# A change to a kernel

A Trainium2 kernel in raw Bass. Each change is traced through the code before it is run; then its result is given, and at the end why.

## The inputs

The reference program's inputs, by name, type and shape:

~~~text
L0_attn_x: float32 [2, 2048, 256]
L0_attn_Wq: float32 [256, 2048]
L0_attn_Wk: float32 [256, 2048]
L0_attn_Wv: float32 [256, 2048]
L0_attn_Wo: float32 [2048, 256]
L0_attn_betas: float32 [1, 16, 1, 128]
L0_ffn_gate_w: float32 [32, 256]
L0_ffn_gate_bias: float32 [32]
L0_ffn_w1: float32 [32, 256, 128]
L0_ffn_w2: float32 [32, 128, 256]
L0_ffn_w3: float32 [32, 256, 128]
L0_ffn_shared_gate: float32 [256, 256]
L0_ffn_shared_up: float32 [256, 256]
L0_ffn_shared_down: float32 [256, 256]
~~~

## The kernel

This version passes the check below. Parts that the changes do not touch are left out, as marked.

~~~python
import math
import concourse.bass as bass
from concourse import mybir
from contextlib import ExitStack
fp32 = mybir.dt.float32
fp32r = mybir.dt.float32r
u32 = mybir.dt.uint32
i32 = mybir.dt.int32
ALU = mybir.AluOpType
ACT = mybir.ActivationFunctionType
AX = mybir.AxisListType
B, S, D = 2, 2048, 256
H, DK = 16, 128
SEG = 64
BLK = 2 * SEG
NBLK = S // BLK
NC = D // 128
HG = 2
NG = H // HG
T = HG * B
ZC = DK + 1
E, F, FS = 32, 128, 256
GR, GE = 4, 8
TOPK = 4
N = B * S
PIECES = H
QR = SEG // PIECES
CAP = 2 * (256 * TOPK // E)
ROW = D + E
# ... lines 30 to 34 left out
BIG = 3.4028234663852886e38
# ... lines 36 to 39 left out
STEP_PLACE = 23760
def stand_alone(eng, noted):
    eng.sem_inc(noted, 1)
def link_on(eng, sem, base, noted=None):
    count = [0]
    def link(ins, alone=False):
        count[0] += 1
        ins.then_inc(sem, 1)
        eng.wait_ge(sem, base + count[0])
        if alone:
            stand_alone(eng, noted)
    return link
def layer(nc, ctx, io, scratch, out):
    def sb(name, shape, dt=fp32):
        return ctx.enter_context(nc.sbuf_tensor(name, shape, dt))
    def sem(name):
        return ctx.enter_context(nc.semaphore(name))
    EB = 4
    NB = E // EB
# ... lines 59 to 65 stand in the diff
    QUARTERS = N // QUART
# ... lines 67 to 73 stand in the diff
        def take(shape, dt=fp32):
            size = math.prod(shape[1:])
            t = region[0:shape[0], at[0]:at[0] + size]
            at[0] += size
            if dt != fp32:
                t = t.bitcast(dt)
            dims = "abcde"[:len(shape) - 1]
            return t if len(shape) == 2 else t.rearrange(
                "p (%s) -> p %s" % (" ".join(dims), " ".join(dims)),
                **dict(zip(dims, shape[1:])))
        return take
    with ExitStack() as first:
        w_hi, w_lo = (first.enter_context(nc.sbuf_tensor(name, [128, NG, 3, NC, HG * DK], fp32r))
                      for name in ("w_hi", "w_lo"))
    shared_place = sb("shared_place", [128, 2 * NG * 3 * NC * HG * DK])
    with ExitStack() as first:
        xt_hi, xt_lo = (first.enter_context(nc.sbuf_tensor(name, [128, NC, 2, BLK], fp32r))
                        for name in ("xt_hi", "xt_lo"))
        step_place = first.enter_context(nc.sbuf_tensor("step_place", [128, STEP_PLACE], fp32))
    expert_place = sb("expert_place", [128, STEP_PLACE + 2 * NC * 2 * BLK])
    take = carve(shared_place)
    sg = take([128, NC, FS])
    su = take([128, NC, FS])
    sd = take([128, FC, D])
    sil = take([128, FC, TG * B * BLK])
    sh = take([128, FC, TG * B * BLK])
    xt = take([128, 5 * TG, NC, B, BLK])
    acc = take([128, NBLK, B, D])
    toks = take([128, E, CAP])
# ... lines 103 to 132 stand in the diff
    gw, betas = x_res[0:E, 0, :], x_res[0:H, 1, 0:DK]
    sigq = take([128, 2, HG, 2, B, SEG])
    sigk = take([128, 2, HG, 2, B, SEG])
# ... lines 136 to 139 left out
    val = take([128, 2, HG, DK])
    vb = take([128, 2, HG, DK])
    vo = take([128, 2, HG, DK])
    ksig = take([128, HG, 2, DK])
    sm = take([128, T, SEG])
    pd = take([128, T, SEG])
    smx = take([128, T])
    ssum = take([128, T])
# ... lines 148 to 154 stand in the diff
    mask = take([128, SEG])
    ident = sb("ident", [128, 128])
    by_piece = [take([128, 128]) for i in range(2)]
# ... lines 158 to 163 stand in the diff
    ln_x, ln_x1 = [{part: sb(f"{part}_{of}", [128, B] + width) for part, width in
                    (("st", [6]), ("mv", [2]), ("v", []), ("rs", []), ("a", []), ("b", []))}
                   for of in ("x", "x1")]
    zero = sb("zero", [128, ZEROS])
    gwt = sb("gwt", [128, NC, E])
    gbias = sb("gbias", [128, B, E])
    eg = sb("eg", [128, B, E])
    gsx = sb("gsx", [128, B, 10])
    gtop = sb("gtop", [128, B, 8])
    glist = sb("glist", [128, B, 8])
    grp = sb("grp", [128, B, 10])
    gm = sb("gm", [128, B, GR])
    tmpa = sb("tmpa", [128, B, E])
    tmpx = sb("tmpx", [128, B, E + 4])
    ttop = sb("ttop", [128, B, 8])
    tlist = sb("tlist", [128, B, 8])
    trp = sb("trp", [128, B, E + 4])
    pick = sb("pick", [128, B, E])
    wsel = sb("wsel", [128, B, E])
    wsum = sb("wsum", [128, 3, B])
    desc = sb("desc", [B * E, BLK])
    small = sil[:, :, :].rearrange("p a c -> p (a c)")
# ... lines 186 to 193 stand in the diff
    bank_s, bank_a, bank_o = bank("bank_s"), bank("bank_a"), bank("bank_o")
    chain_k, chain_q = bank("chain_k"), bank("chain_q")
    bank_g, bank_u, bank_d = [bank_q, chain_k], [bank_k, chain_q], [bank_s, bank_v]
    bank_t, bank_h = bank_o, [bank_a, bank_g[0]]
    bank_ht, bank_y = bank_g[1], bank_u[0]
    bank_m = [bank_u[1], bank_d[0]]
    names = ("w_arrived w_hi_done w_lo_done wo_arrived bt_arrived bt_exp bt_step bt_ready bt_stored "
             "rows_arrived ident_ready "
             "gw_arrived gwt_mm gwt_ready gb_arrived const_ready zero_ready zeroed desc_ready "
             "x_arrived xres_arrived x_normed xt_mm xt_hi_ready xt_lo_ready "
             "q_mm k_mm v_mm s_mm kt_mm pt_mm numk_mm numq_mm upd_mm av_mm att_mm wo_mm "
             "q_raw q_exp q_min q_sig k_raw k_exp k_min k_sig v_ready vb_ready vo_ready ksig_ready "
# ... lines 206 to 212 stand in the diff
             "top_step sel_mm idx_ready toks_stored toks_arrived ident_kept merge_ready hits_ready "
             "target_step out_idx_ready g_mm u_mm sil_ready sh_ready d_mm acc_ready "
             "added t_mm rt_ready h_mm silu_ready hh_ready ht_mm ht_ready y_mm ys_ready m_mm yo_ready "
             "wc_ready y_added out_stored").split()
    s2 = {n: sem("p2_" + n) for n in names2}
    we_arrived = [sem(f"we_arrived{i}") for i in range(NB)]
    gathered = [sem(f"gathered{p}") for p in range(NP)]
    xt_arrived = [sem(f"xt_arrived{g}") for g in range(NTG)]
    acc_arrived = [sem(f"acc_arrived{k}") for k in range(NK)]
    ROUNDS = CAP // 8
    ROWS = [slice(0, SEG), slice(SEG, BLK)]
# ... lines 224 to 226 left out
        for blk in range(NBLK):
# ... lines 228 to 230 left out
    def _(sp):
        def load_w(g):
            if g:
                sp.wait_ge(s["w_lo_done"], g)
            for m in range(3):
                w = io[("Wq", "Wk", "Wv")[m]].rearrange("(c p) n -> p c n", p=128)
                sp.dma_start(w_in[:, m, :, :], w[:, :, g * HG * DK:(g + 1) * HG * DK]
                             ).then_inc(s["w_arrived"], 16)
        x_blocks = io["x"].rearrange("b (n p) d -> n p b d", p=BLK)
        sp.dma_start(x_in[:, :, :], x_blocks[0]).then_inc(s["x_arrived"], 16)
        load_w(0)
        sp.dma_start(gw, io["gate_w"]).then_inc(s["gw_arrived"], 16)
        sp.wait_ge(s["bt_ready"], 1)
        sp.dma_start(scratch["betas"], bt[1]).then_inc(s["bt_stored"], 16)
        load_w(1)
        sp.wait_ge(s["bt_stored"], 16)
        sp.dma_start(beta_rows[:, :, :].rearrange("p h d -> p (h d)"),
                     scratch["betas"].rearrange("h d -> (h d)").unsqueeze(0)
                     .to_broadcast([128, H * DK])).then_inc(s["rows_arrived"], 16)
        sp.dma_start(wo[:, :, :], io["Wo"].rearrange("(h p) n -> p h n", p=128)
# ... lines 251 to 257 stand in the diff
                sp.dma_start(x_in[:, :, :], nxt.rearrange("n p b d -> p (n b) d")
                             ).then_inc(s["x_arrived"], 16)
            if first:
                for g in range(2, NG):
# ... lines 262 to 266 left out
            if first:
                spare = scratch["rows"][N:N + CAP, :].rearrange("n d -> (n d)").rearrange(
# ... lines 269 to 271 left out
            else:
                store_columns(blk)
# ... lines 274 to 279 stand in the diff
            part = (scratch["y_parts"][blk:blk + 1] if isinstance(blk, int)
                    else scratch["y_parts"][bass.ds(blk, 1)])
            sp.dma_start(part.rearrange("n p (k m) -> p (n k) m", m=ZEROS),
# ... lines 283 to 291 left out
        def at(ap, blk):
            return ap[blk - 1:blk] if isinstance(blk, int) else ap[bass.ds(blk - 1, 1)]
        def store_x1(blk):
            sp.wait_ge(s["x1_ready"], blk)
            sp.dma_start(at(scratch["x1"], blk).rearrange("n p d -> p (n d)"),
                         x1[:, :, :].rearrange("p b d -> p (b d)")).then_inc(s["x1_stored"], 16)
        def store_columns(blk):
            sp.wait_ge(s["x1t_ready"], blk)
            sp.dma_start(at(scratch["x1t"], blk).rearrange("n p d -> p (n d)"),
                         x1t[:, :, :, :].rearrange("p c b t -> p (c b t)")
                         ).then_inc(s["x1t_stored"], 16)
        def store_routing(blk):
            sp.wait_ge(s["gate_step"], GATE_STEPS * blk)
# ... lines 305 to 310 stand in the diff
                                           "p n b d -> p n (b d)"),
                         scratch[n][r].rearrange("n p d -> p n d")).then_inc(done[k], 16)
# ... lines 313 to 349 stand in the diff
        sp.wait_ge(s2["h_mm"], NP)
        sp.wait_ge(s2["added"], 16 * NP)
        for k in range(NK):
            for b in range(B):
                sp.dma_start(yt[:, k * YB:(k + 1) * YB, b, :], y[:, k * YB:(k + 1) * YB, b, :]
                             ).then_inc(acc_arrived[k], 16)
        def store(lo, hi):
            for b in range(B):
                sp.dma_start(o[:, lo:hi, b, :], acc[:, lo:hi, b, :]).then_inc(s2["out_stored"], 16)
        for k in range(NK - 1):
            sp.wait_ge(s2["y_added"], k + 1)
            store(k * YB, (k + 1) * YB)
        sp.wait_ge(s2["y_added"], NK)
        store((NK - 1) * YB, NBLK - TG)
        for k in range(NBLK - TG, NBLK):
            sp.wait_ge(s2["acc_ready"], k + 1)
            store(k, k + 1)
        sp.wait_ge(s2["out_stored"], 16 * B * (NK + TG))
    @block.gpsimd
    def _(pool):
# ... lines 370 to 389 left out
        for b in range(B):
            nc.gpsimd.iota(desc[b * E:(b + 1) * E, :], pattern=[[-1, BLK]], base=N - b * S,
                           channel_multiplier=0, allow_small_or_imprecise_dtypes=True
                           ).then_inc(s["desc_ready"], 1)
# ... lines 394 to 419 left out
        pool.wait_ge(s["desc_ready"], B)
# ... lines 421 to 424 left out
        nc.gpsimd.memset(first_half[HALF[0], :], 1.0).then_inc(s2["id_ready"], 1)
# ... lines 426 to 433 left out
        def body(blk, first, last):
            for g in range(NG):
                n = blk * NG + g
                nxt = not (last and g == NG - 1)
# ... lines 438 to 445 left out
                nc.gpsimd.tensor_tensor(pd[:, :, :], sm[:, :, :],
                                        sinv[:, :].unsqueeze(2).to_broadcast([128, T, SEG]),
                                        ALU.mult).then_inc(s["p_ready"], 1)
                if nxt:
                    cap_keys(n + 1)
                values_attended(n, start)
                if nxt:
                    cap_queries(n + 1)
                    values_kept(n + 1, (g + 1) % NG)
        blocks(pool, body)
        pool.wait_ge(s["gate_step"], GATE_STEPS * NBLK)
        last_rows = scratch["rows"][0:N, :].rearrange("(b n p) d -> n p b d", b=B, p=BLK)
        pool.dma_start(last_rows[NBLK - 1:NBLK].rearrange("n p b d -> p (n b) d"), xrow[:, :, :]
                       ).then_inc(s2["last_row_stored"], 16)
# ... lines 460 to 466 stand in the diff
                pool.wait_ge(s2["t_mm"], p - RB + 1)
                pool.wait_ge(s2["wc_ready"], (p - RB) // 2 + 1)
            pool.indirect_dma_start(
                out=rows_in[:, p % RB, :], out_offset=None, in_=scratch["rows"],
                in_offset=bass.IndirectOffsetOnAxis(ap=idx[:, p:p + 1], axis=0),
                bounds_check=N + CAP - 1).then_inc(gathered[p], 16)
        def scatter(q):
            pool.wait_ge(s2["out_idx_ready"], q + 1)
            if q:
                pool.wait_ge(s2["added"], 32 * q)
            for k in range(2):
                p = 2 * q + k
                pool.wait_ge(s2["yo_ready"], p + 1)
                pool.indirect_dma_start(
                    out=scratch["y"],
                    out_offset=bass.IndirectOffsetOnAxis(ap=oidx[:, p:p + 1], axis=0),
                    in_=yo[:, p, :], in_offset=None, bounds_check=N + JUNK - 1,
                    compute_op=ALU.add).then_inc(s2["added"], 16)
# ... lines 485 to 488 left out
        pool.dma_start(toks[:, :, :].rearrange("p e c -> p (e c)"),
                       scratch["toks"].rearrange("e c -> (e c)").unsqueeze(0)
                       .to_broadcast([128, E * CAP])).then_inc(s2["toks_arrived"], 16)
# ... lines 492 to 497 left out
        pool.wait_ge(s2["added"], 16 * NP)
    @block.scalar
    def _(act):
# ... lines 501 to 526 left out
        def values(n, first_ever=False):
            act.wait_ge(s["v_mm"], n + 1)
# ... lines 529 to 538 left out
        def read_out(n, par, seg):
            act.wait_ge(s["rdq_ready"], 2 * n + seg + 1)
# ... lines 541 to 544 left out
            ins.then_inc(s["am_ready"], 1)
        def attended(n, g, blk):
            act.wait_ge(s["att_mm"], n + 1)
            if blk is not None:
                act.wait_ge(s["wo_mm"], blk)
# ... lines 550 to 556 left out
            ins.then_inc(s["att_ready"], 1)
# ... lines 558 to 569 left out
        def body(blk, first, last):
            for g in range(NG):
                n = blk * NG + g
                par = g % 2
                nxt = not (last and g == NG - 1)
                read_out(n, par, 0)
                act.wait_ge(s["s_shifted"], n + 1)
                nc.scalar.activation(sm[:, :, :], sm[:, :, :], ACT.Exp, scale=KSCALE
# ... lines 578 to 583 stand in the diff
                    queries(n + 1)
                act.wait_ge(s["pt_mm"], n + 1)
                nc.scalar.activation(pt[:, :, :, :].rearrange("p j s q -> p (j s q)"),
                                     bank_s[:, HG * BLK:2 * HG * BLK], ACT.Copy
                                     ).then_inc(s["pt_ready"], 1)
                read_out(n, par, 1)
                if first and g + 2 < NG:
# ... lines 591 to 595 left out
                if g == NG - 1 and not first:
                    act.wait_ge(s["x1t_stored"], 16 * blk)
                if g == NG - 2 and not last:
                    act.wait_ge(s["v_mm"], n + 2)
# ... lines 600 to 607 left out
        def side_x1t(blk):
            act.wait_ge(s["x1t_mm"], blk)
            nc.scalar.activation(x1t[:, :, :, :].rearrange("p c b t -> p (c b t)"), bank_o[:, :],
                                 ACT.Copy).then_inc(s["x1t_ready"], 1)
        def shared_silu(g, fc):
            act.wait_ge(s2["g_mm"], FC * g + fc + 1)
            if g:
                act.wait_ge(s2["sh_ready"], FC * (g - 1) + fc + 1)
            nc.scalar.activation(sil[:, fc, :], bank_g[fc][:, :], ACT.Silu
                                 ).then_inc(s2["sil_ready"], 1)
        blocks(act, body)
        attended(NT - 1, NG - 1, None)
        for part in (0, 2):
            ins = nc.scalar.activation(merge[:, :, part, CAP:128],
# ... lines 622 to 628 stand in the diff
        for g in range(1, FRONT):
            for fc in range(FC):
                shared_silu(g, fc)
        def columns(p):
# ... lines 633 to 635 left out
            nc.scalar.activation(rt[:, p % 2, :, :], bank_t[:, 0:NC * 128], ACT.Copy
                                 ).then_inc(s2["rt_ready"], 1)
        def silu(p):
# ... lines 639 to 641 left out
            nc.scalar.activation(hs[:, :], bank_h[p % 2][:, 0:F], ACT.Silu
                                 ).then_inc(s2["silu_ready"], 1)
        def hidden_columns(p):
# ... lines 645 to 647 left out
            nc.scalar.activation(ht[:, :], bank_ht[:, 0:128], ACT.Copy).then_inc(s2["ht_ready"], 1)
# ... lines 649 to 653 left out
        act.wait_ge(s2["sh_ready"], FC * FRONT)
# ... lines 655 to 668 left out
    def _(dve):
# ... lines 670 to 711 left out
        def xt_lo_part(count):
            dve.wait_ge(s["xt_hi_ready"], count)
            nc.vector.tensor_tensor(xt_lo[:, :, :, :].rearrange("p c s t -> p (c s t)"),
                                    bank_o[:, :],
# ... lines 716 to 723 left out
        def sigma_k(n, par):
            dve.wait_ge(s["k_min"], n + 1)
            nc.vector.scalar_tensor_tensor(
# ... lines 727 to 733 stand in the diff
            dve.wait_ge(s["numq_mm"], 2 * n + seg + 1)
            nc.vector.reciprocal(rdq[:, seg, :], chain_q[:, DK:DK + ZC + 1:ZC]
                                 ).then_inc(s["rdq_ready"], 1)
            if seg == 0:
                dve.wait_ge(s["vb_ready"], n + 1)
            dve.wait_ge(s["rdk_ready"], 2 * n + seg + 1)
            for j in range(HG):
                ins = nc.vector.scalar_tensor_tensor(
                    out=dl[seg][:, j, 0:DK], in0=chain_k[:, j * ZC:j * ZC + DK],
                    scalar=rdk[:, seg, j:j + 1], in1=vb[:, seg, j, :],
                    op0=ALU.mult, op1=ALU.subtract)
            ins.then_inc(s["dl_ready"], 1)
        def state(n, g, seg):
            dve.wait_ge(s["upd_mm"], 2 * n + seg + 1)
            for b in range(B):
                m = mem[:, HG * g:HG * g + HG, b, :]
                ins = nc.vector.tensor_tensor(
                    m, m, (chain_k, chain_q)[b][:, 0:HG * ZC].rearrange("p (j z) -> p j z", j=HG),
                    ALU.subtract)
            ins.then_inc(s["mem_ready"], 1)
# ... lines 754 to 759 left out
        def residual(blk):
            dve.wait_ge(s["wo_mm"], blk)
            dve.wait_ge(s["x1_stored"], 16 * blk)
# ... lines 763 to 772 left out
        def x1_apply(blk):
            dve.wait_ge(s["row_stored"], 16 * blk)
# ... lines 775 to 790 left out
        def gate_groups(blk):
# ... lines 792 to 796 left out
            for b in range(B):
                ins = v.match_replace(out=grp[:, b, :], in_to_replace=glist[:, b, :],
                                      in_values=gsx[:, b, :], imm_value=BIG)
# ... lines 800 to 811 left out
        def gate_picks(blk):
            link, v = gate_link(blk, 13), nc.vector
            for b in range(B):
                ins = v.match_replace(out=trp[:, b, :], in_to_replace=tlist[:, b, :],
                                      in_values=tmpx[:, b, :], imm_value=BIG)
            link(ins)
            link(v.tensor_scalar(pick[:, :, :], trp[:, :, 0:E], BIG, None, ALU.is_equal))
        def gate_weights(blk):
            link, v = gate_link(blk, PICK_STEP), nc.vector
            link(v.tensor_tensor(wsel[:, :, :], score[:, :, :], pick[:, :, :], ALU.mult))
            link(v.tensor_reduce(wsum[:, 0, :], wsel[:, :, :], axis=AX.X, op=ALU.add))
            link(v.tensor_scalar_add(wsum[:, 1, :], wsum[:, 0, :], 1e-20))
            link(v.reciprocal(wsum[:, 2, :], wsum[:, 1, :]))
            for b in range(B):
                ins = v.tensor_scalar(xrow[:, b, D:ROW], wsel[:, b, :], wsum[:, 2, b:b + 1], 2.0,
                                      ALU.mult, ALU.mult)
            link(ins)
# ... lines 829 to 852 stand in the diff
        x_stats(1)
        x_newton(1, 0, NEWTONS)
# ... lines 855 to 858 left out
        link = link_on(dve, s["bt_step"], 0)
        link(nc.vector.tensor_scalar_add(bt[0], bt[0], 1.0))
        nc.vector.reciprocal(bt[1], bt[0]).then_inc(s["bt_ready"], 1)
        nc.vector.memset(mem[:, :, :, 0:DK], 0.0)
        nc.vector.memset(mem[:, :, :, DK:ZC], 1.0 / DK)
        for seg in range(2):
            nc.vector.memset(dl[seg][:, :, DK:ZC], -1.0)
# ... lines 866 to 873 left out
        def shared_mul(g, fc):
            dve.wait_ge(s2["sil_ready"], FC * g + fc + 1)
            dve.wait_ge(s2["u_mm"], FC * g + fc + 1)
            if g:
                dve.wait_ge(s2["d_mm"], TG * g)
            nc.vector.tensor_tensor(sh[:, fc, :], sil[:, fc, :], bank_u[fc][:, :], ALU.mult
                                    ).then_inc(s2["sh_ready"], 1)
        def shared_add(g, k):
            dve.wait_ge(s2["d_mm"], TG * g + k + 1)
            a = acc[:, TG * g + k, :, :].rearrange("p b d -> p (b d)")
            nc.vector.tensor_tensor(a, a, bank_d[k][:, :], ALU.add).then_inc(s2["acc_ready"], 1)
        link = link_on(dve, s2["top_step"], 0)
        def top8(out, values, r):
            link(nc.vector.max(out[:, 8 * r:8 * r + 8], values))
            link(nc.vector.match_replace(out=values, in_to_replace=out[:, 8 * r:8 * r + 8],
                                         in_values=values, imm_value=-1.0))
        dve.wait_ge(s["const_ready"], 3)
        dve.wait_ge(s["gb_arrived"], 16)
        def body(blk, first, last):
            for g in range(NG):
                n = blk * NG + g
                nxt = not (last and g == NG - 1)
                if not (first and g == 0):
                    dve.wait_ge(s["am_ready"], 2 * n)
# ... lines 898 to 913 left out
                nc.vector.reciprocal(sinv[:, :], ssum[:, :]).then_inc(s["s_inv"], 1)
# ... lines 915 to 923 left out
                if g == 4 and not last:
# ... lines 925 to 928 left out
                    gate_groups(blk)
                if g == 7 and not first:
# ... lines 931 to 937 stand in the diff
                    x1_stats(blk)
                if g == 2 and not first:
                    x1_newton(blk, 1, 2)
                if g == 3 and not last:
# ... lines 942 to 946 left out
                if g == 7 and not first:
                    gate_weights(blk)
# ... lines 949 to 978 stand in the diff
        gate_best(NBLK)
# ... lines 980 to 998 stand in the diff
        link(nc.vector.scalar_tensor_tensor(out=idxf[:, 0, :], in0=sel[:, :], scalar=0.0,
                                            in1=spare[:, :], op0=ALU.is_equal, op1=ALU.mult))
        link(nc.vector.scalar_tensor_tensor(out=idxf[:, 1, :], in0=sel[:, :], scalar=-1.0,
                                            in1=idxf[:, 0, :], op0=ALU.mult, op1=ALU.add))
        link(nc.vector.tensor_scalar_add(idxf[:, 2, :], idxf[:, 1, :], float(N)))
# ... lines 1004 to 1012 stand in the diff
            flat = rows_in[:, :, :].rearrange("p k d -> p (k d)")
            for h in range(2):
                at = 2 * q % RB * ROW + D + 4 * q + h
                ins = nc.vector.tensor_copy(wc[HALF[h], 2 * q:2 * q + 2],
                                            flat[HALF[h], at:at + ROW + 3:ROW + 2])
            ins.then_inc(s2["wc_ready"], 1)
        def hidden(p):
# ... lines 1020 to 1022 left out
            nc.vector.tensor_tensor(hh[:, :], hs[:, :], bank_h[p % 2][:, F:2 * F], ALU.mult
                                    ).then_inc(s2["hh_ready"], 1)
        def scaled(p):
# ... lines 1026 to 1029 left out
            nc.vector.tensor_scalar(ys[:, p % 4, :], bank_y[:, 0:D], wc[:, p:p + 1], None,
                                    ALU.mult).then_inc(s2["ys_ready"], 1)
# ... lines 1032 to 1059 left out
        for i in range(NP + 3):
# ... lines 1061 to 1066 left out
            if i == 6:
                dve.wait_ge(acc_arrived[NK - 1], 16)
# ... lines 1069 to 1077 left out
        def sum_add(k):
            dve.wait_ge(acc_arrived[k], 16 + 16 * B)
            dve.wait_ge(s2["acc_ready"], min((k + 1) * YB, NBLK - TG))
# ... lines 1081 to 1097 left out
        dve.wait_ge(s2["y_added"], NK)
# ... lines 1099 to 1101 left out
    def _(pe):
        mm = nc.tensor.matmul
# ... lines 1104 to 1150 left out
        def numerators(n, g, seg):
            if not (isinstance(n, int) and n == 0 and seg == 0):
                pe.wait_ge(s["mem_ready"], 2 * n + seg)
# ... lines 1154 to 1163 left out
        def update(n, seg):
            pe.wait_ge(s["dl_ready"], 2 * n + seg + 1)
            pe.wait_ge(s["am_ready"], 2 * n + seg + 1)
            for j in range(HG):
                for b in range(B):
                    ins = mm((chain_k, chain_q)[b][:, j * ZC:(j + 1) * ZC],
                             ksig[ROWS[b], j, seg, :], dl[seg][ROWS[b], j, :],
                             start=True, stop=True)
            ins.then_inc(s["upd_mm"], 1)
        def attend(n, more):
# ... lines 1174 to 1177 left out
            if not (isinstance(n, int) and n == 0):
                pe.wait_ge(s["att_ready"], n)
# ... lines 1180 to 1203 left out
        def project_out(lo, hi, n=None):
            if lo == 0:
                pe.wait_ge(s["att_ready"], n)
# ... lines 1207 to 1211 left out
            if hi == PIECES:
                ins.then_inc(s["wo_mm"], 1)
# ... lines 1214 to 1227 left out
        def pick_transposes(blk):
            pe.wait_ge(s["gate_step"], GATE_STEPS * (blk - 1) + PICK_STEP)
            nc.tensor.transpose(bank_o[0:B * E, 0:BLK], pick[:, :, :].rearrange("p b e -> p (b e)"),
                                ident[:, :]).then_inc(s["pickt_mm"], 1)
# ... lines 1232 to 1243 left out
        project_v(0).then_inc(s["v_mm"], 1)
# ... lines 1245 to 1247 left out
        def shared_half(g, fc, which):
            w, bank_w, done = ((sg, bank_g, "g_mm"), (su, bank_u, "u_mm"))[which]
            if g:
                pe.wait_ge(s2["sil_ready"] if which == 0 else s2["sh_ready"], FC * (g - 1) + fc + 1)
            x = xt[:, TG * XSLOT[g]:TG * XSLOT[g] + TG]
            for c in range(NC):
                ins = mm(bank_w[fc][:, :], w[:, c, fc * 128:(fc + 1) * 128],
                         x[:, :, c, :, :].rearrange("p n b t -> p n (b t)"),
                         start=c == 0, stop=c == NC - 1)
            ins.then_inc(s2[done], 1)
        def shared_up(g, fc):
            if fc == 0:
                pe.wait_ge(xt_arrived[g], 16)
            for which in range(2):
                shared_half(g, fc, which)
        def shared_down(g):
            pe.wait_ge(s2["sh_ready"], FC * g + FC)
            for k in range(TG):
                if g:
                    pe.wait_ge(s2["acc_ready"], TG * (g - 1) + k + 1)
                for b in range(B):
                    for fc in range(FC):
                        col = (k * B + b) * BLK
                        ins = mm(bank_d[k][:, b * D:(b + 1) * D], sh[:, fc, col:col + BLK],
# ... lines 1272 to 1278 stand in the diff
        def columns(p):
            pe.wait_ge(gathered[p], 16)
            if p:
# ... lines 1282 to 1284 left out
            for c in range(NC):
# ... lines 1286 to 1288 left out
        def up(p):
            if p % 2 == 0:
                pe.wait_ge(we_arrived[p // 2], 48)
            pe.wait_ge(s2["rt_ready"], p + 1)
            if p >= 2:
                pe.wait_ge(s2["hh_ready"], p - 1)
# ... lines 1295 to 1301 stand in the diff
            pe.wait_ge(s2["hh_ready"], p + 1)
            if p:
                pe.wait_ge(s2["ht_ready"], p)
            nc.tensor.transpose(bank_ht[:, 0:128], hh[:, :], ident[:, :]).then_inc(s2["ht_mm"], 1)
        def down(p):
            pe.wait_ge(s2["ht_ready"], p + 1)
# ... lines 1308 to 1314 stand in the diff
            pe.wait_ge(s2["merge_ready"], q + 1)
            pe.wait_ge(s2["ys_ready"], 2 * q + 2)
            if q:
                pe.wait_ge(s2["yo_ready"], 2 * q)
            else:
                pe.wait_ge(s2["acc_ready"], TG * FRONT)
            y0, y1 = ys[:, 2 * q % 4, :], ys[:, (2 * q + 1) % 4, :]
            mm(bank_m[0][:, 0:D], merge[:, q % MB, 0, :], y0, start=True, stop=False)
            mm(bank_m[0][:, 0:D], merge[:, q % MB, 1, :], y1, start=False, stop=True
               ).then_inc(s2["m_mm"], 1)
            mm(bank_m[1][:, 0:D], merge[:, q % MB, 2, :], y1, start=True, stop=True
               ).then_inc(s2["m_mm"], 1)
        def body(blk, first, last):
            for g in range(NG):
                n = blk * NG + g
                gn = (g + 1) % NG
                nxt = not (last and g == NG - 1)
# ... lines 1332 to 1335 left out
                if nxt:
                    if g == NG - 1:
                        pe.wait_ge(s["xt_lo_ready"], blk + 2)
# ... lines 1339 to 1349 stand in the diff
                    pe.wait_ge(s["x_normed"], blk + 2)
                    x_transposes()
                if g == 0 and not first:
                    pe.wait_ge(s["pickv_ready"], blk)
# ... lines 1354 to 1356 left out
                if nxt:
                    project_v(gn).then_inc(s["v_mm"], 1)
                if g == 0 and not first:
                    project_out(8, PIECES)
# ... lines 1361 to 1363 left out
                    logits(blk)
                if g == NG - 1 and not first:
# ... lines 1366 to 1398 stand in the diff
                columns(i + 1)
            if i < NP:
# ... lines 1401 to 1408 left out
        for g in range(FRONT, NTG):
            shared_up(g, 0)
            if g > FRONT:
                shared_down(g - 1)
            shared_up(g, 1)
        shared_down(NTG - 1)
def build(nc, args, out):
    io = dict(zip(("x", "Wq", "Wk", "Wv", "Wo", "betas", "gate_w", "gate_bias", "w1", "w2", "w3",
                   "shared_gate", "shared_up", "shared_down"), args))
    scratch = {
# ... lines 1419 to 1424 stand in the diff
    }
    scratch["y_parts"] = scratch["y"].rearrange("n d -> (n d)").rearrange(
        "(a p m) -> a p m", a=NBLK, p=128)
    with ExitStack() as ctx:
        layer(nc, ctx, io, scratch, out)
# ... lines 1430 to 1453 left out
~~~

## The check

Each version is built for the chip and then run in the instruction-level simulator with its race detector on. The run must end, and the outputs must be finite and agree with the reference within bounds. A version can fail by a data race, a semaphore race, a deadlock, NaN or inf, wrong values, a read of memory that it has not written, or a refusal by the build. The simulator fills memory that was never written with NaN and refuses most reads of bytes that still belong to an earlier tile. The race detector takes semaphore waits and drains, with what follows from them, as order. Queue order serves between TensorE's matmuls and transposes, except in the row-tile case below; on another engine it does not order a compute instruction's write after an earlier compute instruction's read, whatever the distance. It also counts as data races, when nothing orders them, two engines on one PSUM bank and 32-partition quadrant, reads included; two matmuls from different row tiles of one tiling mode into one bank and quadrant; and two Pool instructions in which different Q7 cores both read or both write the same 16 partitions, the cores being counted from each operand's start partition. A wait on an engine's compute instruction covers its earlier compute instructions. Most reads of SBUF or PSUM bytes last written under another tensor's name are refused, padding included.

## Change 1, to the kernel above

~~~diff
--- before.py
+++ after.py
@@ -59,7 +59,8 @@
     NP = E // 2
     TG = 2
     NTG = NBLK // TG
-    FRONT = 3
+    FRONT = 4
+    PART = (NBLK - 2) // 2 * BLK
     RB = 8
     MB = 4
     FC = FS // 128
@@ -67,7 +68,7 @@
     YB = 4
     NK = NBLK // YB
     NT = NBLK * NG
-    XSLOT = [0, 1, 2, 4, 0, 1, 2, 3]
+    XSLOT = [0, 1, 2, 4, 4, 0, 1, 2]
     HALF = [slice(0, CAP), slice(CAP, 2 * CAP)]
     def carve(region):
         at = [0]
@@ -103,30 +104,33 @@
     merge = take([128, MB, 3, 128])
     ys = take([128, 4, D])
     rows_in = take([128, RB, ROW])
-    pool_last = take([E, B, CAP + BLK])
     sel = take([E, CAP])
     idxf = take([E, 3, CAP])
     tokf = take([128, NP])
     idx = take([128, NP], u32)
+    first_picks = shared_place[:, NG * 3 * NC * HG * DK:NG * 3 * NC * HG * DK + PART]
+    first_kept = shared_place[:, NG * 3 * NC * HG * DK + PART:NG * 3 * NC * HG * DK + PART + CAP]
+    flat_toks = toks[0:E, :, :].rearrange("p e c -> p (e c)")
+    at = 4 * CAP + B * BLK
+    mid, last_picks = flat_toks[:, 0:at], flat_toks[:, at:at + CAP + B * BLK]
     hits = take([128, NP])
     target = take([128, 3, NP])
     oidx = take([128, NP], u32)
     wc = take([128, NP])
     take = carve(expert_place)
-    w13 = take([128, E, NC, 2, F])
-    w2 = take([128, E, D])
+    we = take([128, NB, EB * (NC * 2 * F + D)])
+    w13 = we[:, :, 0:EB * NC * 2 * F].rearrange("p i (e c w f) -> p i e c w f", e=EB, c=NC, w=2)
+    w2 = we[:, :, EB * NC * 2 * F:EB * (NC * 2 * F + D)].rearrange("p i (e d) -> p i e d", e=EB)
     take = carve(step_place)
     w_flat = sb("w_in", [128, 3 * NC * HG * DK])
     w_in = w_flat[:, :].rearrange("p (m c n) -> p m c n", m=3, c=NC)
     x1 = w_flat[:, 0:B * D].rearrange("p (b d) -> p b d", b=B)
     xrow = w_flat[:, B * D:B * (D + ROW)].rearrange("p (b d) -> p b d", b=B)
-    earliest = [w_flat[0:B * E, B * (D + ROW):B * (D + ROW) + CAP + BLK],
-                sb("earliest", [B * E, CAP + BLK])]
+    pickv = w_flat[0:B * E, B * (D + ROW):B * (D + ROW) + BLK]
     at = B * (D + ROW + BLK)
     score, scb, g8 = (w_flat[:, at + i * B * E:at + (i + 1) * B * E] for i in range(3))
     score, scb = (t.rearrange("p (b e) -> p b e", b=B) for t in (score, scb))
     g8 = g8.rearrange("p (b r k) -> p b r k", b=B, r=GR)
-    wo = take([128, H, D])
     mem = take([128, H, B, ZC])
     x_in = take([128, B, D])
     x_res = sb("x_res", [128, B, D])
@@ -148,7 +152,6 @@
     sinv = take([128, T])
     pt = take([128, HG, 2, SEG])
     am = take([128, 2, 2, HG, DK])
-    att = take([128, B * PIECES, BLK])
     dl = [take([128, HG, ZC]) for seg in range(2)]
     rdk = take([128, 2, HG])
     rdq = take([128, 2, HG])
@@ -158,6 +161,8 @@
     x1t = sb("x1t", [128, NC, B, BLK])
     bt = x1t[0:H, 0, 0, :], x1t[0:H, 0, 1, :]
     beta_rows = take([128, H, DK])
+    att = take([128, B * PIECES, BLK])
+    wo = take([128, H, D])
     spare = take([E, CAP])
     first_half = take([128, 1])
     junk = take([128, NP])
@@ -186,8 +191,7 @@
     rt = small[:, 0:2 * NC * 128].rearrange("p (a c m) -> p a c m", a=2, c=NC)
     hs, hh, ht = (small[:, at:at + 128] for at in range(2 * NC * 128, 2 * NC * 128 + 3 * 128, 128))
     yo = xt[:, 0:4 * TG].rearrange("p n c b t -> p (n c b t)").rearrange("p (k d) -> p k d", k=NP)
-    yt = w13[:, 0:E // 2].rearrange("p e c w f -> p (e c w f)").rearrange(
-        "p (n b d) -> p n b d", n=NBLK, b=B)
+    yt = expert_place[:, 0:NBLK * B * D].rearrange("p (n b d) -> p n b d", n=NBLK, b=B)
     def bank(name):
         return ctx.enter_context(nc.psum_tensor(name, [128, 512], fp32))
     bank_q, bank_k, bank_v = bank("bank_q"), bank("bank_k"), bank("bank_v")
@@ -206,7 +210,7 @@
              "s_masked s_max s_shifted s_exp s_sum s_inv p_ready pt_ready "
              "rdk_ready rdq_ready dl_ready am_ready mem_ready att_summed att_ready "
              "x1_ready x1_normed x1_stored x1t_mm x1t_ready x1t_stored lg_mm lg_exp "
-             "row_stored pickt_mm pickv_ready list_step lists_kept ln1_step ln2_step gate_step "
+             "row_stored pickt_mm pickv_ready pickv_stored picks_arrived list_step lists_kept ln1_step ln2_step gate_step "
              "dve_noted pool_noted").split()
     s = {n: sem(n) for n in names}
     names2 = ("last_row_stored shared_arrived id_ready spare_ready "
@@ -251,7 +255,17 @@
                      ).then_inc(s["wo_arrived"], 16)
         sp.dma_start(gbias[:, :, :], io["gate_bias"].unsqueeze(0).unsqueeze(0)
                      .to_broadcast([128, B, E])).then_inc(s["gb_arrived"], 16)
+        def load_picks():
+            sp.wait_ge(s["pickv_stored"], 16 * B * (NBLK - 2))
+            sp.wait_ge(s["v_mm"], NT - NG + 1)
+            for q in range(4):
+                b, part = divmod(q, 2)
+                at = b * S + part * PART
+                sp.dma_start(first_picks[q * E:(q + 1) * E, :], scratch["picks"][:, at:at + PART]
+                             ).then_inc(s["picks_arrived"], 16)
         def body(blk, first, last):
+            if last:
+                load_picks()
             if not last:
                 sp.wait_ge(s["xt_mm"], blk + 1)
                 nxt = x_blocks[bass.ds(blk + 1, 1)] if not first else x_blocks[1:2]
@@ -274,6 +288,8 @@
                 if last:
                     shared_loads()
                 store_routing(blk)
+                if not last:
+                    store_picks(blk)
         def zero_part(blk):
             if isinstance(blk, int) and blk == 0:
                 sp.wait_ge(s["zero_ready"], 1)
@@ -305,6 +321,12 @@
             rows = scratch["rows"][0:N, :].rearrange("(b n p) d -> n p b d", b=B, p=BLK)
             rows = at(rows, blk).rearrange("n p b d -> p (n b) d")
             sp.dma_start(rows, xrow[:, :, :]).then_inc(s["row_stored"], 16)
+        def store_picks(blk):
+            sp.wait_ge(s["pickv_ready"], blk)
+            for b in range(B):
+                at = b * S + (blk - 1) * BLK
+                sp.dma_start(scratch["picks"][:, at:at + BLK], pickv[b * E:(b + 1) * E, :]
+                             ).then_inc(s["pickv_stored"], 16)
         def load_blocks(t, n, k, done):
             r = slice(k * YB, (k + 1) * YB)
             sp.dma_start(t[:, r].rearrange("p n a b c -> p n (a b c)" if len(t.shape) == 5 else
@@ -313,37 +335,45 @@
         def load_batch(i):
             e = slice(i * EB, (i + 1) * EB)
             for which, n in enumerate(("w1", "w3")):
-                sp.dma_start(w13[:, e, :, which, :].rearrange("p e c f -> p (e c) f"),
+                sp.dma_start(w13[:, i, :, :, which, :].rearrange("p e c f -> p (e c) f"),
                              io[n][e].rearrange("e (c p) f -> p (e c) f", p=128)
                              ).then_inc(we_arrived[i], 16)
-            sp.dma_start(w2[:, e, :], io["w2"][e].rearrange("e p d -> p e d")
+            sp.dma_start(w2[:, i, :, :], io["w2"][e].rearrange("e p d -> p e d")
                          ).then_inc(we_arrived[i], 16)
         def load_columns(g):
             r = slice(g * TG, (g + 1) * TG)
             sp.dma_start(xt[:, XSLOT[g] * TG:(XSLOT[g] + 1) * TG].rearrange("p n a b c -> p n (a b c)"),
                          scratch["x1t"][r].rearrange("n p d -> p n d")).then_inc(xt_arrived[g], 16)
         def shared_loads():
-            sp.wait_ge(s["v_mm"], NT)
+            sp.wait_ge(s["v_mm"], NT - NG + 4)
             for t, n in ((sg, "shared_gate"), (su, "shared_up"), (sd, "shared_down")):
                 sp.dma_start(t[:, :, :], io[n].rearrange("(c p) f -> p c f", p=128)
                              ).then_inc(s2["shared_arrived"], 16)
-            sp.wait_ge(s["x1t_stored"], 16 * (NBLK - 1))
-            sp.wait_ge(s["x1_stored"], 16 * NBLK)
             load_columns(0)
-            for k in range(3):
-                load_blocks(acc, "x1", k, acc_arrived)
-                load_columns(k + 1)
+            load_columns(1)
+            sp.wait_ge(s["v_mm"], NT - NG + 6)
+            load_columns(2)
+            load_columns(3)
         blocks(sp, body)
+        sp.wait_ge(s["v_mm"], NT)
+        sp.wait_ge(s["lists_kept"], 1)
+        sp.wait_ge(s["x1_stored"], 16 * NBLK)
+        for k in range(NK - 1):
+            load_blocks(acc, "x1", k, acc_arrived)
+        sp.wait_ge(s["att_ready"], NT)
+        for i in range(5):
+            load_batch(i)
         store_x1(NBLK)
+        for i in range(5, NB):
+            load_batch(i)
         store_columns(NBLK)
-        sp.wait_ge(s["wo_mm"], NBLK)
-        for i in range(NB):
-            load_batch(i)
         sp.wait_ge(s["x1t_stored"], 16 * NBLK)
         sp.wait_ge(s["x1_stored"], 16 * (NBLK + 1))
         load_blocks(acc, "x1", NK - 1, acc_arrived)
-        for g in range(4, NTG):
-            sp.wait_ge(s2["added"], 64 * (g - 3))
+        sp.wait_ge(s2["u_mm"], 4 * FC)
+        load_columns(4)
+        for g in range(5, NTG):
+            sp.wait_ge(s2["added"], 64 * (g - 4))
             load_columns(g)
         y = scratch["y"][0:N, :].rearrange("(b n p) d -> p n b d", b=B, p=BLK)
         o = out.rearrange("b (n p) d -> p n b d", p=BLK)
@@ -460,7 +490,7 @@
         pool.wait_ge(s["row_stored"], 16 * NBLK)
         pool.wait_ge(s2["last_row_stored"], 16)
         pool.wait_ge(s["zeroed"], 16 * (NBLK + 1))
-        pool.wait_ge(s2["top_step"], 2 * ROUNDS + 3)
+        pool.wait_ge(s2["top_step"], 4 * ROUNDS + 3)
         pool.dma_start(scratch["toks"], idxf[:, 2, :]).then_inc(s2["toks_stored"], 16)
         def gather(p):
             if p >= RB:
@@ -578,6 +608,8 @@
                                      ).then_inc(s["s_exp"], 1)
                 if nxt:
                     keys(n + 1)
+                else:
+                    shared_silu(0, 0)
                 if not (first and g == 0):
                     attended(n - 1, (g - 1) % NG, None if first or g == 0 else blk)
                 if nxt:
@@ -622,7 +654,6 @@
                                        ident[:, CAP:128].unsqueeze(1).to_broadcast([128, MB, CAP]),
                                        ACT.Copy)
         ins.then_inc(s2["ident_kept"], 1)
-        shared_silu(0, 0)
         shared_silu(0, 1)
         side_x1t(NBLK)
         logits_exp(NBLK)
@@ -727,7 +758,12 @@
                 out=sigk[:, par, :, :, :, :].rearrange("p j s b t -> p (j s b t)"),
                 in0=bank_k[:, :], scalar=0.0, in1=ex_k[:, :], op0=ALU.max, op1=ALU.add
                 ).then_inc(s["k_sig"], 1)
-        def delta(n, seg):
+        def delta(n, seg, more=True):
+            if not more:
+                dve.wait_ge(s["numq_mm"], 2 * n + seg + 1)
+                nc.vector.reciprocal(rdq[:, seg, :], chain_q[:, DK:DK + ZC + 1:ZC]
+                                     ).then_inc(s["rdq_ready"], 1)
+                return
             dve.wait_ge(s["numk_mm"], 2 * n + seg + 1)
             nc.vector.reciprocal(rdk[:, seg, :], chain_k[:, DK:DK + ZC + 1:ZC]
                                  ).then_inc(s["rdk_ready"], 1)
@@ -829,24 +865,28 @@
         def picks(blk):
             dve.wait_ge(s["pickt_mm"], blk)
             dve.wait_ge(s["desc_ready"], B + blk - 1)
-            if blk == NBLK:
+            if blk >= NBLK - 1:
+                to = mid[:, 4 * CAP:] if blk < NBLK else last_picks[:, CAP:]
                 for b in range(B):
                     e = slice(b * E, (b + 1) * E)
-                    ins = nc.vector.tensor_tensor(pool_last[:, b, CAP:CAP + BLK], bank_o[e, 0:BLK],
+                    ins = nc.vector.tensor_tensor(to[:, b * BLK:(b + 1) * BLK], bank_o[e, 0:BLK],
                                                   desc[e, :], ALU.mult)
                 ins.then_inc(s["pickv_ready"], 1)
-                return
-            nc.vector.tensor_tensor(earliest[blk % 2][:, CAP:CAP + BLK], bank_o[0:B * E, 0:BLK],
-                                    desc[:, :], ALU.mult).then_inc(s["pickv_ready"], 1)
-            dve.wait_ge(s["pickv_ready"], blk + 1)
-            nc.vector.tensor_scalar_add(desc[:, :], desc[:, :], -float(BLK)
-                                        ).then_inc(s["desc_ready"], 1)
-        def earliest_of(blk, r):
-            link = link_on(dve, s["list_step"], 2 * ROUNDS * (blk - 1) + 2 * r + 1)
-            have, kept = earliest[blk % 2], earliest[(blk + 1) % 2][:, 8 * r:8 * r + 8]
-            link(nc.vector.max(kept, have[:, :]))
-            link(nc.vector.match_replace(out=have[:, :], in_to_replace=kept, in_values=have[:, :],
-                                         imm_value=-1.0))
+            else:
+                dve.wait_ge(s["pickv_stored"], 16 * B * (blk - 1))
+                nc.vector.tensor_tensor(pickv, bank_o[0:B * E, 0:BLK], desc[:, :], ALU.mult
+                                        ).then_inc(s["pickv_ready"], 1)
+            if blk < NBLK:
+                dve.wait_ge(s["pickv_ready"], blk + 1)
+                nc.vector.tensor_scalar_add(desc[:, :], desc[:, :], -float(BLK)
+                                            ).then_inc(s["desc_ready"], 1)
+        def first_earliest(k):
+            dve.wait_ge(s["list_step"], k) if k else dve.wait_ge(s["picks_arrived"], 16 * 4)
+            kept = first_kept[:, k // 2 * 8:k // 2 * 8 + 8]
+            ins = (nc.vector.max(kept, first_picks) if k % 2 == 0 else
+                   nc.vector.match_replace(out=first_picks, in_to_replace=kept,
+                                           in_values=first_picks, imm_value=-1.0))
+            ins.then_inc(s["list_step"], 1)
         for done, count in (("x1_stored", 16), ("row_stored", 16), ("pickv_ready", 1)):
             nc.vector.sem_inc(s[done], count)
         nc.vector.memset(zero[:, :], 0.0).then_inc(s["zero_ready"], 1)
@@ -931,7 +971,9 @@
                     gate_picks(blk)
                 if nxt:
                     sigma_k(n + 1, (g + 1) % 2)
-                delta(n, 1)
+                if last and g:
+                    first_earliest(2 * g - 1)
+                delta(n, 1, nxt)
                 if g == 0 and not last:
                     x_newton(blk + 2, 0, 1)
                 if g == 1 and not first:
@@ -949,30 +991,33 @@
                     picks(blk)
                 if nxt:
                     sigma_q(n + 1, (g + 1) % 2)
-                if blk == 1 and g == NG - 1:
-                    nc.vector.memset(earliest[1][:, 0:CAP], 0.0).then_inc(s["list_step"], 1)
-                    dve.wait_ge(s["list_step"], 1)
-                if blk > 1:
-                    earliest_of(blk - 1, g)
+                if last:
+                    first_earliest(2 * g)
                 if first and g + 2 < NG:
                     split_lo(g + 2)
-                state(n, g, 1)
+                if nxt:
+                    state(n, g, 1)
                 if g == NG - 2 and not last:
                     dve.wait_ge(s["v_mm"], n + 2)
                     xt_lo_part(blk + 2)
         blocks(dve, body)
         attended(NT - 1, (NG - 1) % 2)
+        first_earliest(2 * ROUNDS - 1)
+        dve.wait_ge(s["list_step"], 2 * ROUNDS)
+        for q in range(4):
+            ins = nc.vector.tensor_copy(mid[:, q * CAP:(q + 1) * CAP],
+                                        first_kept[q * E:(q + 1) * E, :])
+        ins.then_inc(s["lists_kept"], 1)
+        shared_mul(0, 0)
+        dve.wait_ge(s["pickv_ready"], NBLK)
+        dve.wait_ge(s["lists_kept"], 1)
         for r in range(ROUNDS):
-            earliest_of(NBLK - 1, r)
-        for b in range(B):
-            ins = nc.vector.tensor_copy(pool_last[:, b, 0:CAP],
-                                        earliest[NBLK % 2][b * E:(b + 1) * E, 0:CAP])
-        ins.then_inc(s["lists_kept"], 1)
+            top8(last_picks, mid, r)
         residual(NBLK)
         x1_stats(NBLK)
         x1_newton(NBLK, 0, NEWTONS)
         x1_apply(NBLK)
-        shared_mul(0, 0)
+        shared_mul(0, 1)
         gate_scores(NBLK)
         gate_group_sums(NBLK)
         gate_groups(NBLK)
@@ -980,19 +1025,16 @@
         gate_picks(NBLK)
         gate_weights(NBLK)
         picks(NBLK)
-        shared_mul(0, 1)
+        shared_mul(1, 0)
         dve.wait_ge(s["pickv_ready"], NBLK + 1)
-        dve.wait_ge(s["lists_kept"], 1)
         for k in range(NK - 1):
             dve.wait_ge(acc_arrived[k], 16)
         for r in range(ROUNDS):
-            top8(sel, pool_last[:, :, :].rearrange("p b c -> p (b c)"), r)
-            if r == 0:
-                shared_mul(1, 0)
+            top8(sel, last_picks, r)
+            if r < 2:
+                shared_add(0, r)
             if r == 2:
                 shared_mul(1, 1)
-            if r in (3, 4):
-                shared_add(0, r - 3)
             if r == 6:
                 shared_mul(2, 0)
         dve.wait_ge(s2["spare_ready"], 1)
@@ -1004,9 +1046,13 @@
         dve.wait_ge(s2["sel_mm"], 1)
         nc.vector.tensor_copy(idx[:, :], bank_t[:, 0:NP]).then_inc(s2["idx_ready"], 1)
         nc.vector.tensor_copy(tokf[:, :], bank_t[:, 0:NP]).then_inc(s2["idx_ready"], 1)
+        shared_mul(2, 1)
         for k in range(TG):
             shared_add(1, k)
-        shared_mul(2, 1)
+        shared_mul(3, 0)
+        for k in range(TG):
+            shared_add(2, k)
+        shared_mul(3, 1)
         def weights(q):
             for k in range(2):
                 dve.wait_ge(gathered[2 * q + k], 16)
@@ -1272,7 +1318,7 @@
                                  sd[:, fc, :], start=fc == 0, stop=fc == FC - 1)
                 ins.then_inc(s2["d_mm"], 1)
         def pair_tokens():
-            pe.wait_ge(s2["top_step"], 2 * ROUNDS + 3)
+            pe.wait_ge(s2["top_step"], 4 * ROUNDS + 3)
             for h in range(2):
                 ins = mm(bank_t[HALF[h], 0:NP], idxf[:, 2, :], ident[0:E, h:E:2], start=True, stop=True)
             ins.then_inc(s2["sel_mm"], 1)
@@ -1295,7 +1341,7 @@
             for c in range(NC):
                 for h in range(2):
                     ins = mm(bank_h[p % 2][HALF[h], 0:2 * F], rt[:, p % 2, c, HALF[h]],
-                             w13[:, 2 * p + h, c, :, :].rearrange("p w f -> p (w f)"),
+                             w13[:, (2 * p + h) // EB, (2 * p + h) % EB, c, :, :].rearrange("p w f -> p (w f)"),
                              start=c == 0, stop=c == NC - 1)
             ins.then_inc(s2["h_mm"], 1)
         def hidden_columns(p):
@@ -1308,7 +1354,7 @@
             if p:
                 pe.wait_ge(s2["ys_ready"], p)
             for h in range(2):
-                ins = mm(bank_y[HALF[h], 0:D], ht[:, HALF[h]], w2[:, 2 * p + h, :],
+                ins = mm(bank_y[HALF[h], 0:D], ht[:, HALF[h]], w2[:, (2 * p + h) // EB, (2 * p + h) % EB, :],
                          start=True, stop=True)
             ins.then_inc(s2["y_mm"], 1)
         def merge_rows(q):
@@ -1339,11 +1385,17 @@
                     if first and g + 1 < NG:
                         pe.wait_ge(s["w_lo_done"], g + 2)
                     project_t(bank_k, gn, 1).then_inc(s["k_mm"], 1)
+                else:
+                    pe.wait_ge(s2["shared_arrived"], 48)
+                    pe.wait_ge(xt_arrived[0], 16)
+                    shared_half(0, 0, 0)
                 if not start:
                     attended_transposes(n - 1, (g - 1) % 2)
                 update(n, 0)
                 if nxt:
                     project_t(bank_q, gn, 0).then_inc(s["q_mm"], 1)
+                else:
+                    shared_half(0, 0, 1)
                 if g == NG - 2 and not last:
                     if not first:
                         pe.wait_ge(s["lg_exp"], blk)
@@ -1366,33 +1418,33 @@
                     pick_transposes(blk)
                 if nxt:
                     key_transposes(n + 1, gn % 2)
-                update(n, 1)
+                    update(n, 1)
                 attend(n, nxt)
                 if nxt:
                     scores(n + 1, False)
                 if start:
                     pe.wait_ge(s["wo_arrived"], 16)
         blocks(pe, body)
-        pe.wait_ge(s["mem_ready"], 2 * NT)
         attended_transposes(NT - 1, (NG - 1) % 2)
         pe.wait_ge(s["pickv_ready"], NBLK)
         project_out(0, PIECES, NT)
-        pe.wait_ge(s2["shared_arrived"], 48)
-        shared_up(0, 0)
         shared_half(0, 1, 0)
+        shared_half(0, 1, 1)
         x1_transposes(NBLK)
         logits(NBLK)
-        shared_half(0, 1, 1)
+        shared_down(0)
         shared_up(1, 0)
         pick_transposes(NBLK)
         shared_up(1, 1)
-        shared_down(0)
         shared_up(2, 0)
         shared_down(1)
+        shared_up(2, 1)
+        shared_up(3, 0)
         pe.wait_ge(s["pickv_ready"], NBLK + 1)
         pair_tokens()
-        shared_up(2, 1)
         shared_down(2)
+        shared_up(3, 1)
+        shared_down(3)
         columns(0)
         for i in range(NP + 3):
             if i + 1 < NP:
@@ -1419,6 +1471,7 @@
         "x1": nc.dram_tensor("x1_rows", (NBLK, 128, B * D), fp32).ap(),
         "x1t": nc.dram_tensor("x1_normed_t", (NBLK, 128, NC * B * BLK), fp32).ap(),
         "rows": nc.dram_tensor("expert_rows", (N + CAP, ROW), fp32).ap(),
+        "picks": nc.dram_tensor("picks", (E, N), fp32).ap(),
         "betas": nc.dram_tensor("beta_all", (H, DK), fp32).ap(),
         "toks": nc.dram_tensor("expert_tokens", (E, CAP), fp32).ap(),
         "y": nc.dram_tensor("expert_sums", (N + JUNK, D), fp32).ap(),
~~~

### Trace

**Step 1. Hunks in order.**
- Constants: FRONT 3→4, new PART = (16−2)//2·128 = 896. XSLOT remapped.
- shared_place: pool_last goes. first_picks and first_kept alias the second half of the weights. mid and last_picks alias toks.
- expert_place: w13 and w2 become per-batch views of `we`. yt is re-expressed.
- w_flat: `earliest` is replaced by one `pickv` [64,128]. att and wo move later in step_place.
- Semaphores: pickv_stored, picks_arrived. DRAM: scratch "picks" (32, 4096).
- SP: load_picks, store_picks, earlier shared_loads, reordered batch loads, new column waits.
- Pool and PE: top_step wait raised to 4·ROUNDS+3.
- ACT: shared_silu(0,0) moves into the last step.
- DVE: delta gains `more`. picks has three destinations. first_earliest replaces earliest_of. The tail is reordered.
- PE: shared_half(0,0,·) moves into the last step. update(n,1) is dropped there, and the mem_ready 2·NT wait is removed.

**Step 2. Constants.** B=2, NBLK=16, NG=8, NT=128, E=32, CAP=64, ROUNDS=8. Two parts of 896 columns make 1792, which is 14 blocks. Blocks 0..13 go through DRAM, block 14 (picks(15)) into mid, and block 15 (picks(16)) into last_picks. The coverage is complete.

**Step 3. Overlay of first_picks.** It begins at 8·3·2·256 = 12288, the start of w_lo, and with first_kept spans 960 columns inside group 0 (1536 wide). load_picks waits v_mm ≥ 121, the V projection of n=120 and the last use of group 0. acc spans 8704..16896 and overlaps it, but the acc loads wait lists_kept ≥ 1. The line `sp.wait_ge(s["lists_kept"], 1)` closes this.

**Step 4. Overlay of mid.** toks starts at 16896, which is w_lo offset 4608, group 3. picks(15) waits pickt_mm 15. That covers earlier PE work, but whether group 3's last projection lies before it depends on the g of pick_transposes. The surrounding lines place it at g=7 of the last block, long after n=123. This is fine.

**Step 5. Early shared loads.** v_mm ≥ 124 frees groups 0..3, and sg, su, sd plus slots 0 and 1 end at column 5632 < 6144. v_mm ≥ 126 frees groups 4 and 5. Slot 2 ends at 6656 and slot 4 spans 7680..8704, below 9216. The removed x1t_stored wait is replaced through ACT's `act.wait_ge(s["x1t_stored"], 16 * blk)` in block 14, before the PE can reach v_mm 124. Blocks 0..7 are stored by then.

**Step 6. Last-step PSUM use.** shared_half(0,0,0) writes bank_q where bank_k was normally written. The numerators for n=127, seg 0 wait mem_ready 254, from state(126,1), which follows sigma_q(127) on DVE. bank_k's last reader is ACT's key_rows(127), and the PE waits ksig_ready 128 before either shared_half. Both banks are free.

**Step 7. Dropped update.** update(127,1) took its am_ready ≥ 256 wait with it, and state(127,1) its upd_mm wait. Does attended(NT−1) on DVE still know that ACT's read_out(127,1) has written am? Its body (lines 754 to 759) is left out, so this stays open and carries no weight here.

**Step 8. The new DRAM path: does store_picks wait for the right write?** Counting pickv_ready: DVE starts with `(("x1_stored", 16), ("row_stored", 16), ("pickv_ready", 1))` and sem_inc, so the value begins at 1. picks(1) makes it 2, and picks(k) makes it k+1. The code agrees in two places: picks itself has `dve.wait_ge(s["pickv_ready"], blk + 1)` after its own write, and the tail waits `NBLK + 1` after picks(NBLK).

store_picks(blk) has `sp.wait_ge(s["pickv_ready"], blk)`, then DMAs pickv to columns b·S+(blk−1)·128.
- blk=1: the wait is for 1, met by the initial sem_inc. picks(1) would give 2.
- blk=7: the wait is for 7, reached by picks(6). picks(7) would give 8.
- blk=14: the wait is for 14, reached by picks(13). picks(14) would give 15.

Each trip is one short.

**Step 9. Does another wait supply the order?** Just before it, store_routing(blk) waits `gate_step` ≥ GATE_STEPS·blk. That chain ends with gate_weights(blk), whose last link writes xrow. DVE's text puts `gate_weights(blk)` ahead of `picks(blk)`, and picks(blk) further waits on pickt_mm from the PE. A wait on an instruction covers earlier ones only, so gate_step does not cover picks(blk). The row store in between is issued, not awaited.

In the other direction, picks(blk) waits pickv_stored ≥ 16·B·(blk−1), the stores of blk−1 and before. It does not wait for the store of blk. So the DMA read and the VectorE write of pickv in block blk have no order either way. A DMA's wait happens on its issuing sequencer before dispatch, and as the Trainium skill's DMA page states, the engines themselves wait on nothing.

**Step 10. What the read would find.** For blk=1, pickv lies in w_flat columns 1088..1216. The w_in loads wrote these under the same tensor name, so no uninitialised read is implied. For later blocks it finds the previous block's picks. The token lists would also be wrong, but only at the end.

**Step 11. Remaining places.** load_picks waits 16·2·14 = 448, exactly the stores of blocks 1..14. we uses 8·3072 = 24576 of 24784 columns. load_columns(4) reuses slot 4 after u_mm 8. Loads 5..7 use slots 0..2 after added 64, 128, 192, matching yo's four entries per slot. The scan counts fit: 16 first_earliest steps, then 16 top8 links into last_picks, 16 into sel and 3 after them, 35 = 4·8+3. The shared_add for g=3 is in left-out lines.

**Step 12. Forecast.** The off-by-one in store_picks leaves pickv's write and its DMA read unordered on every schedule, from block 1 on. It is met long before the tail. Wrong values would follow only if the race went unreported. Step 7's question is later and undecided. A data race on pickv is expected.

Verdict before the run: it fails with a data race (chance of passing: 4 in 100).

### Result

The version failed with a data race.

~~~text
RaceCondition: Single-core race (core 0)
READ(w_in) without proper synchronization with prior op WRITE(w_in) which is DVE instruction #445, but this READ is only synchronized with DVE instructions through #444. The current op is SDMA packets on HWDGE queue of SP (qSPDynamicHW) engines 0,1,2,3,4,5,6,7,8,9,10,11,12,13,14,15 (#40 on engine 0).
Prior Instruction I-7771 : DVE TensorTensor wait:S[pickv_stored]>=0 out=[dt.float32@w_in_set+1088:[[1536, 64], [1, 128]]] in=[dt.float32@bank_o_set:[[512, 64], [1, 128]], dt.float32@desc_set:[[128, 64], [1, 128]]] op=AluOpType.mult  update:S[pickv_ready]++1
Current Instruction I-110 :  SP DMACopy wait:S[pickv_ready]>=1 out=[dt.float32@picks_set:[[4096, 32], [1, 128]]] in=[dt.float32@w_in_set+1088:[[1536, 32], [1, 128]]] queue=qSPDynamicHW mode=Copy oob_is_err=True cce_op=AluOpType.bypass single_packet=False ant_dge_precooked=True  update:S[pickv_stored]+=16
~~~

## Trying a fix

Step 8 found it. The READ is DMACopy I-110 with its wait S[pickv_ready]>=1; the prior WRITE is TensorTensor I-7771, DVE #445, at w_in+1088, while order reaches only #444. The DMA needs blk + 1. Separately, step 7's dropped update likely leaves the tail `attended` without am_ready order, so that is supplied too.

~~~diff
--- before.py
+++ after.py
@@ -323,5 +323,5 @@
             sp.dma_start(rows, xrow[:, :, :]).then_inc(s["row_stored"], 16)
         def store_picks(blk):
-            sp.wait_ge(s["pickv_ready"], blk)
+            sp.wait_ge(s["pickv_ready"], blk + 1)
             for b in range(B):
                 at = b * S + (blk - 1) * BLK
@@ -1002,4 +1002,5 @@
                     xt_lo_part(blk + 2)
         blocks(dve, body)
+        dve.wait_ge(s["am_ready"], 2 * NT)
         attended(NT - 1, (NG - 1) % 2)
         first_earliest(2 * ROUNDS - 1)
~~~

With blk + 1 each store follows picks(blk), and picks(blk + 1) already waits for that store, so pickv is ordered both ways and no uncounted increment can race. ACT's two read_outs per step bring am_ready to 256, so the added wait ends and closes no cycle. The risk left is the reordered tail, whose bank reuse and overlays run here for the first time, partly in left-out lines. Chance of passing: 75 in 100.

The patched version passed the check.

The run confirms that `blk + 1` orders the store after its write: it cures the fault and gives up nothing of the change. One reason in the forecast is too wide: `picks(15)` takes the `if blk >= NBLK - 1:` branch, with no `pickv_stored` wait, and writes `mid`, not `pickv`. The `am_ready` wait rests on left-out lines, as "likely" says, and was not tested alone. The patched version was not run on a chip.

## Why change 1 failed

The check's rule decides: a wait on an engine's compute instruction covers that instruction and its earlier compute instructions, and the seed counts toward the wait. In the kernel before the change there was no `pickv` store. DVE itself read the picks, behind its own `dve.wait_ge(s["pickv_ready"], blk + 1)`, which already allowed for the seed. The chip could be harmed too: by the Trainium skill's DMA page, DMA engines do not wait on semaphores, so only SP's wait before dispatch can hold the copy back, and that wait was one short: the copy could carry stale picks (not run).

The trace in hindsight. Steps 8 and 9 decided it, and both hold.

Step 7 rested on left-out lines and left open whether `attended(NT - 1, ...)` is ordered after the last `am_ready`. The patched version adds `dve.wait_ge(s["am_ready"], 2 * NT)`, that is 256, the count step 7 gave, so it does not have that gap. Whether the failing version would have raced there was not run. The stale contents in step 10 were not run either.

To carry over. When a reader, such as a DMA store, waits on a semaphore that was seeded with an initial increment, count the seed: unless another wait gives the order, check that the wait's value can be reached only after this trip's write, for the first trip and the last.
